# A change to a kernel

A Trainium2 kernel in raw Bass. Each change is traced through the code before it is run; then its result is given, and at the end why.

## The inputs

From the reference program:

~~~python
kernel_name = 'mk_flamingo_gated_d4_seqx_r4_61c94e'
~~~

The reference program's inputs, by name, type and shape:

~~~text
x: float32 [2, 1024, 256]
ctx_1024: float32 [2, 154, 256]
mask_BxS2_bk0: bool [2, 154]
g_xattn: float32 [4]
g_ffn: float32 [4]
L0_xattn_w_q: float32 [256, 256]
L0_xattn_w_k: float32 [256, 256]
L0_xattn_w_v: float32 [256, 256]
L0_ffn_Wr: float32 [256, 8]
L0_ffn_W1: float32 [8, 256, 1024]
L0_ffn_b1: float32 [8, 1024]
L0_ffn_W2: float32 [8, 1024, 256]
L0_ffn_b2: float32 [8, 256]
L1_xattn_ln_x_g: float32 [256]
L1_xattn_ln_x_b: float32 [256]
L1_xattn_ln_l_g: float32 [256]
L1_xattn_ln_l_b: float32 [256]
L1_xattn_q_gamma: float32 [64]
L1_xattn_k_gamma: float32 [64]
L1_xattn_W_q: float32 [256, 256]
L1_xattn_W_kv: float32 [256, 512]
L1_xattn_W_out: float32 [256, 256]
L1_xattn_b_out: float32 [256]
L1_ffn_W1: float32 [8, 256, 512]
L1_ffn_b1: float32 [8, 512]
L1_ffn_W3: float32 [8, 256, 512]
L1_ffn_b3: float32 [8, 512]
L1_ffn_W2: float32 [8, 512, 256]
L1_ffn_b2: float32 [8, 256]
L1_ffn_Wg: float32 [256, 8]
L1_ffn_bg: float32 [8]
L1_ffn_Wf: float32 [256, 256]
L1_ffn_bf: float32 [256]
L2_xattn_w_sim: float32 [768]
L2_xattn_b_sim: float32 [1]
L2_xattn_W_qv: float32 [1024, 256]
L2_xattn_b_qv: float32 [256]
L2_ffn_gate_w: float32 [8, 256]
L2_ffn_gate_b: float32 [8]
L2_ffn_rms_w: float32 [8]
L2_ffn_w1: float32 [8, 256, 512]
L2_ffn_b1: float32 [8, 512]
L2_ffn_w2: float32 [8, 512, 256]
L2_ffn_b2: float32 [8, 256]
L3_xattn_ln_g: float32 [256]
L3_xattn_ln_b: float32 [256]
L3_xattn_Wq: float32 [256, 1024]
L3_xattn_Wkv: float32 [256, 2048]
L3_xattn_Wm: float32 [256, 1024]
L3_xattn_Wo: float32 [1024, 256]
L3_xattn_bo: float32 [256]
L3_ffn_wg: float32 [32, 256]
L3_ffn_w1: float32 [32, 256, 256]
L3_ffn_w2: float32 [32, 256, 256]
L3_ffn_w3: float32 [32, 256, 256]
L3_ffn_sw1: float32 [256, 256]
L3_ffn_sw2: float32 [256, 256]
L3_ffn_sw3: float32 [256, 256]
~~~

## The kernel

This version passes the check below. Parts that the changes do not touch are left out, as marked.

~~~python
from contextlib import ExitStack, contextmanager
import concourse.bass as bass
from concourse import mybir
F32 = mybir.dt.float32
F32R = mybir.dt.float32r
I32 = mybir.dt.int32
U32 = mybir.dt.uint32
ALU = mybir.AluOpType
ACT = mybir.ActivationFunctionType
AX = mybir.AxisListType
P = 128
BATCH, SEQ, D = 2, 1024, 256
TOKENS = BATCH * SEQ
TILES = TOKENS // P
BATCH_TILES = SEQ // P
DC = D // P
# ... lines 17 to 22 left out
    def __init__(self, engine, sem, first=0):
        self.engine, self.sem, self.first, self.n = engine, sem, first, 0
# ... lines 25 to 32 left out
def expert(weights, e):
    return weights[bass.ds(e, 1), :, :].rearrange("a r c -> (a r) c")
# ... lines 35 to 79 left out
def turn_act(act, chip, s, psum, scale=None, bias=None):
# ... lines 81 to 95 left out
    def sb(name, shape, dtype=F32):
        return stack.enter_context(nc.sbuf_tensor(f"{stage}_{name}", shape, dtype))
# ... lines 98 to 100 left out
    def sem(name):
        semaphores.append(nc.alloc_semaphore(name=f"{stage}_{name}"))
        return semaphores[-1]
# ... lines 104 to 112 left out
        sb, _, _ = scope(nc, stack, "chip", clear=False)
        self.x = sb("x", [P, TILES, D])
        self.xt = sb("xt", [P, DC, TOKENS])
# ... lines 116 to 124 left out
        self.before = sb("before", [P, P])
        self.ident = sb("ident", [P, P])
# ... lines 127 to 132 left out
        sb, psum, sem = scope(nc, stack, "setup")
# ... lines 134 to 178 left out
        sb, psum, sem = scope(nc, stack, "l0a")
# ... lines 180 to 183 left out
        xt = sb("xt", [P, 2, DC, P])
# ... lines 185 to 191 left out
        w_loaded, wv_turned, wv_kept, wqk_done, wqk_kept, keys_done, keys_kept = (sem(n) for n in (
            "w_loaded", "wv_turned", "wv_kept", "wqk_done", "wqk_kept", "keys_done", "keys_kept"))
        values_done, values_kept, norm_steps, staged, turned, xt_kept = (sem(n) for n in (
            "values_done", "values_kept", "norm_steps", "staged", "turned", "xt_kept"))
# ... lines 196 to 239 left out
            def run(i, more):
                for u in range(BATCH):
                    pe.wait_ge(xt_kept, i * 2 + (u + 1))
                    for c in range(DC):
                        ins = pe.matmul(pb[:, u, 0:CTX], xt[:, u, c, :], keys[:, c, u * CTX:(u + 1) * CTX],
                                        start=c == 0, stop=c == DC - 1)
                    ins.then_inc(scored, 1)
                if more:
                    turn(i + 1)
                for u in range(BATCH):
                    pe.wait_ge(exped, i * 2 + (u + 1))
                    for c, (row, rows) in enumerate(CHUNKS):
                        ins = pe.transpose(pc[0:rows, u, c * P:(c + 1) * P], probs[:, u, row:row + rows], chip.ident[:])
                    ins.then_inc(probs_turned, 1)
                for u in range(BATCH):
                    pe.wait_ge(probs_kept, i * 4 + (2 * u + 2))
                    for c, (row, rows) in enumerate(CHUNKS):
                        ins = pe.matmul(pd[:, u, 0:D], probs_t[0:rows, u, c, :], values[0:rows, u, c, :],
                                        start=c == 0, stop=c == 1)
                    ins.then_inc(out_done, 1)
# ... lines 260 to 271 left out
            def run(i, more):
                for u in range(BATCH):
                    act.wait_ge(maxed, i * 2 + (u + 1))
                    act.activation(probs[:, u, :], pb[:, u, 0:CTX], ACT.Exp, bias=neg_max[:, u:u + 1],
                                   accum_out=total[:, u:u + 1]).then_inc(exped, 1)
                if more:
                    keep(i + 1)
# ... lines 279 to 294 left out
            def run(i, more):
                for u in range(BATCH):
                    dve.wait_ge(scored, i * 2 + (u + 1))
                    dve.tensor_reduce(neg_max[:, u:u + 1], pb[:, u, 0:CTX], AX.X, ALU.max, negate=True).then_inc(maxed, 1)
                if more:
                    normalize(i + 1)
                for u in range(BATCH):
                    dve.wait_ge(probs_turned, i * 2 + (u + 1))
                    for c, (row, rows) in enumerate(CHUNKS):
                        dve.tensor_copy(probs_t[0:rows, u, c, :], pc[0:rows, u, c * P:(c + 1) * P]).then_inc(probs_kept, 1)
                for u in range(BATCH):
                    t = i + u * BATCH_TILES
                    step = Steps(dve, dve_steps, i * 6 + 3 * u)
                    step(dve.reciprocal(factor[:, u:u + 1], total[:, u:u + 1]))
                    step(dve.tensor_scalar(factor[:, u:u + 1], factor[:, u:u + 1], chip.gates[:, 0:1], None, ALU.mult))
                    dve.wait_ge(out_done, i * 2 + (u + 1))
                    step(dve.scalar_tensor_tensor(tile_of(chip.x, t), pd[:, u, 0:D], factor[:, u:u + 1], tile_of(chip.x, t),
                                                  ALU.mult, ALU.add))
# ... lines 313 to 361 left out
        yield engine.snap(g, min_val=1, max_val=max_tiles)
# ... lines 363 to 367 left out
def l0_ffn(nc, chip, I):
    E, F = 8, 1024
    FC = F // P
    HB = 4
    CB = FC // HB
    MAX_TILES = TILES + E - 1
# ... lines 374 to 377 left out
        sb, psum, sem = scope(nc, stack, "l0f")
        wr = sb("wr", [P, DC, E])
        w1, w2 = sb("w1", [P, 2, DC, F]), sb("w2", [P, 2, FC, D])
# ... lines 381 to 390 left out
        hidden, y_tile = sb("hidden", [P, FC, P]), sb("y_tile", [P, D])
        fetched = sb("fetched", [P, TILES, D])
        p_route = psum("p_route", [P, 512])
        p_xt = psum("p_xt", [P, 512])
        p_hidden = psum("p_hidden", [P, HB, 512])
        p_y = psum("p_y", [P, 512])
# ... lines 397 to 403 left out
        w_loaded = [sem("w_loaded0"), sem("w_loaded1")]
# ... lines 405 to 468 left out
            def turn_rows(loads):
                pe.wait_ge(x_loaded, loads)
                for c in range(DC):
                    ins = pe.transpose(p_xt[:, c * P:(c + 1) * P], x_tile[:, c * P:(c + 1) * P], chip.ident[:])
                ins.then_inc(x_turned, 1)
# ... lines 474 to 560 left out
def l1_ffn(nc, chip, I):
    E, F, K = 8, 512, 2
    FC = F // P
    MAX_TILES = K * TILES + E - 1
# ... lines 565 to 567 left out
    with ExitStack() as stack:
        sb, psum, sem = scope(nc, stack, "l1f")
        wg, wf = sb("wg", [P, DC, E]), sb("wf", [P, DC, D])
        w1, w3, w2 = sb("w1", [P, 2, DC, F]), sb("w3", [P, 2, DC, F]), sb("w2", [P, 2, FC, D])
# ... lines 572 to 584 left out
        h3, h13, hidden, y_tile = sb("h3", [P, FC, P]), sb("h13", [P, FC, P]), sb("hidden", [P, FC, P]), sb("y_tile", [P, D])
# ... lines 586 to 588 left out
        p_xt = psum("p_xt", [P, 512])
        p_h = psum("p_h", [P, 4, 512])
        p_y = psum("p_y", [P, 512])
# ... lines 592 to 599 left out
        w_loaded = [sem("w_loaded0"), sem("w_loaded1")]
# ... lines 601 to 659 left out
        def _(pe):
# ... lines 661 to 676 left out
            def turn_rows(loads):
                pe.wait_ge(x_loaded, loads)
                for c in range(DC):
                    ins = pe.transpose(p_xt[:, c * P:(c + 1) * P], x_tile[:, c * P:(c + 1) * P], chip.ident[:])
                ins.then_inc(x_turned, 1)
# ... lines 682 to 720 left out
        def _(act):
# ... lines 722 to 728 left out
            def run_expert(e, u, reload):
# ... lines 730 to 734 left out
                if reload:
                    done = act.snap(g, min_val=1, max_val=MAX_TILES + 1)
# ... lines 737 to 816 left out
def l2_attention(nc, chip, I):
    with ExitStack() as stack:
        sb, psum, sem = scope(nc, stack, "l2a")
# ... lines 820 to 828 left out
        tile_min, batch_min, shift, sums, inv_sums = sb("tile_min", [P, 2]), sb("batch_min", [1, 2]), sb("shift", [P, 2]), sb("sums", [P, 2]), sb("inv_sums", [P, 2])
# ... lines 830 to 853 left out
        def _(pe):
# ... lines 855 to 900 left out
            def multiply_out(i):
                if i == 0:
                    pe.wait_ge(w_loaded, 16)
                pe.wait_ge(hq_kept, i + 1)
                pe.wait_ge(xhq_kept, i + 1)
                if i >= 2:
                    pe.wait_ge(added, i - 1)
                for u in range(BATCH):
                    tokens = slice((i + u * STEPS) * P, (i + u * STEPS + 1) * P)
                    out = po[:, i % 2, u * D:(u + 1) * D]
                    for c in range(DC):
                        pe.matmul(out, hq_t[:, c, tokens], w[:, 1, c, :], start=c == 0, stop=False)
                    for c in range(DC):
                        ins = pe.matmul(out, xhq_t[:, c, tokens], w[:, 2, c, :], start=False, stop=c == DC - 1)
                ins.then_inc(out_done, 1)
# ... lines 916 to 1073 left out
def l2_ffn(nc, chip, I):
    E, F = 8, 512
    FC = F // P
    BLOCK = 512
    BLOCKS = TOKENS // BLOCK
    with ExitStack() as stack:
        sb, psum, sem = scope(nc, stack, "l2f")
        gate_rows, gate_w = sb("gate_rows", [E, D]), sb("gate_w", [P, DC, E])
        gate_b, rms_w = sb("gate_b", [P, E]), sb("rms_w", [P, E])
        w, w_hi, w_lo = sb("w", [P, 2, 2, DC * F]), sb("w_hi", [P, 2, 2, DC * F], F32R), sb("w_lo", [P, 2, 2, DC * F], F32R)
# ... lines 1084 to 1088 left out
        hidden = sb("hidden", [P, FC, BLOCK])
        hidden_hi, hidden_lo = sb("hidden_hi", [P, 2, FC, BLOCK], F32R), sb("hidden_lo", [P, 2, FC, BLOCK], F32R)
        y, b2_sum = chip.xn, sb("b2_sum", [P, D])
        p_h, p_y, p_s = psum("p_h", [P, FC, 512]), psum("p_y", [P, 2, 512]), psum("p_s", [P, 2, 512])
        turn = TurnSemaphores(sem, "t")
        (loaded, gate_turned, gate_kept, norm_steps, routed, squared, exped, route_steps, h_done, h_kept, pair_kept, y_done, y_kept, added) = (
            sem(n) for n in ("loaded", "gate_turned", "gate_kept", "norm_steps", "routed", "squared", "exped", "route_steps",
                             "h_done", "h_kept", "pair_kept", "y_done", "y_kept", "added"))
        w_hi_made, w_lo_made, x_hi_made, x_lo_made, lo_made, passed = (sem(n) for n in ("w_hi_made", "w_lo_made", "x_hi_made", "x_lo_made", "lo_made", "passed"))
        logits_made = sem("logits_made")
        w_loaded = [sem("w_loaded0"), sem("w_loaded1")]
# ... lines 1100 to 1130 left out
        def _(pe):
# ... lines 1132 to 1145 left out
            def run(i, more):
                first = more
                def make_hidden(n):
                    u, b = n // BLOCKS, n % BLOCKS
                    at = i * (2 * BLOCKS) + n
                    if b == 0:
                        pe.wait_ge(w_lo_made, i * 2 + (u + 1))
                    if first:
                        pe.wait_ge(x_lo_made, b + 1)
                    tokens = slice(b * BLOCK, (b + 1) * BLOCK)
                    for f in range(FC):
                        pe.wait_ge(h_kept, at * FC + (f + 1))
                        for c in range(DC):
                            columns = slice(c * F + f * P, c * F + (f + 1) * P)
                            for part, (a, x) in enumerate(((w_hi, x_hi), (w_hi, x_lo), (w_lo, x_hi))):
                                ins = pe.matmul(p_h[:, f, :], a[:, u, 0, columns], x[:, c, tokens],
                                                start=c == 0 and part == 0, stop=c == DC - 1 and part == 2)
                        ins.then_inc(h_done, 1)
                def multiply_out(n):
                    u, b = n // BLOCKS, n % BLOCKS
                    at = i * (2 * BLOCKS) + n
                    pe.wait_ge(lo_made, at * FC + FC + FC)
                    for bank in range(2):
                        pe.wait_ge(y_kept, at * 2 + (bank + 1))
                        for half in range(2):
                            j = 2 * bank + half
                            for f in range(FC):
                                for part, (h, a) in enumerate(((hidden_hi, w_hi), (hidden_hi, w_lo), (hidden_lo, w_hi))):
                                    ins = pe.matmul(p_y[:, bank, half * D:(half + 1) * D], h[:, n % 2, f, j * P:(j + 1) * P],
                                                    a[:, u, 1, f * D:(f + 1) * D], start=f == 0 and part == 0,
                                                    stop=f == FC - 1 and part == 2)
                        ins.then_inc(y_done, 1)
                make_hidden(0)
                for n in range(2 * BLOCKS):
                    if n + 1 < 2 * BLOCKS:
                        make_hidden(n + 1)
                    multiply_out(n)
# ... lines 1183 to 1208 left out
        def _(dve):
# ... lines 1210 to 1240 left out
            def add_up(i, n):
                b = n % BLOCKS
                for bank in range(2):
                    dve.wait_ge(y_done, i * (4 * BLOCKS) + (2 * n + bank + 2 + 4 * BLOCKS))
                    part = y[:, b * 4 + 2 * bank:b * 4 + 2 * bank + 2, :].rearrange("p t d -> p (t d)")
                    dve.tensor_tensor(part, p_y[:, bank, :], part, ALU.add).then_inc(y_kept, 1)
            def run(i, more):
                for n in range(2 * BLOCKS):
                    at = i * (2 * BLOCKS) + n
                    for f in range(FC):
                        dve.wait_ge(h_kept, at * FC + (f + 1 + FC))
                        dve.tensor_tensor(hidden_lo[:, n % 2, f, :], hidden[:, f, :], hidden_hi[:, n % 2, f, :].bitcast(F32),
                                          ALU.subtract).then_inc(lo_made, 1)
                    if n >= 1:
                        add_up(i, n - 1)
                    if n == 1:
                        split_weights(i * 2 + 1, 1)
                    if n == BLOCKS + 1 and more:
                        split_weights(i * 2 + 2, 0)
                add_up(i, 2 * BLOCKS - 1)
# ... lines 1261 to 1274 left out
HEAD = 64
KEYS = SEQ + CTX
KEY_CHUNKS = 10
BLOCK = 512
# ... lines 1279 to 1288 left out
    row, rows = CHUNKS[c - BATCH_TILES]
# ... lines 1290 to 1302 left out
        self.names, self.done, self.read, self.maxima = names, done, read, maxima
# ... lines 1304 to 1311 left out
class Attention:
    def __init__(self, sb, psum, sem, projected, gate, split=False, out_t=None):
# ... lines 1314 to 1357 left out
    def cycle(self, unit):
        done, read = self.uses_before(unit)
        return Uses(self.order, done, read, unit * 16 + 16)
    def last(self, unit):
        done, read = self.uses_before(unit)
        return Uses(list(FIRST_OUT + LAST_OUT + OWN_FIRST), done, read, 0)
    def epilogue(self, unit):
        done, read = self.uses_before(unit)
# ... lines 1366 to 1372 left out
        self.row, self.ones, self.columns = row, ones, columns
# ... lines 1374 to 1391 left out
    bank = a.side[:, uses.bank(name), :]
# ... lines 1393 to 1397 left out
        ins = pe.transpose(bank[0:8, 0:P], a.maxima[:, h * 8:h * 8 + 8], chip.ident[:])
# ... lines 1399 to 1405 left out
        ins = pe.matmul(bank[:, 0:D], a.out_t[:, 1 - u, t * P:(t + 1) * P], project.w_out(unit), start=True, stop=True)
# ... lines 1407 to 1411 left out
        ins = pe.matmul(bank[:, 0:D], a.out_t[:, u, t * P:(t + 1) * P], project.w_out(unit + 1), start=True, stop=True)
    else:
        ins = project.pe(pe, bank, name, unit, u)
# ... lines 1415 to 1427 left out
        at, end = c * BLOCK, min((c + 1) * BLOCK, KEYS)
        masked = mask is not None and c == 2
        ins = pe.matmul(banks[:, c, 0:end - at], lhs, a.k1[:, u, h, at:end], start=True, stop=not masked)
# ... lines 1431 to 1436 left out
    at = {}
# ... lines 1438 to 1441 left out
        at[name] = 14 + 2 * j
    at["nA"], at["nB"] = 24, 38
    for j, name in enumerate(LAST_OUT):
        at[name] = 28 + 2 * j
    for j, name in enumerate(OWN_FIRST):
        at[name] = 36 + j
    return at
def attention_pe(pe, chip, a, unit, u, uses, project, mask=None, following=True):
    slots = side_slots(bool(a.parts))
    pe.wait_ge(a.k_doubled, unit * 96 + 96)
    before = uses.read
    for bank in range(2):
# ... lines 1454 to 1458 left out
        row, rows = key_chunk(c)
# ... lines 1460 to 1473 left out
        row, rows = key_chunk(c)
# ... lines 1475 to 1488 left out
    for at in range(0, SLOTS_OF_UNIT, a.slots_together):
# ... lines 1490 to 1506 left out
        row, rows = key_chunk(c)
# ... lines 1508 to 1530 left out
def keep_part_act(act, a, uses, name, unit, u):
    if name[0] in "noe":
        return
    bank = a.side[:, uses.bank(name), :]
# ... lines 1535 to 1543 left out
    to, columns = (a.q1 if name[0] == "q" else a.k1), part_columns(name)
# ... lines 1545 to 1547 left out
def keep_part_dve(dve, a, uses, name, unit, u):
    bank = a.side[:, uses.bank(name), :]
# ... lines 1550 to 1567 left out
    columns = part_columns(name)
# ... lines 1569 to 1573 left out
        ins = dve.tensor_tensor(out, bank[hi, 0:columns.stop - columns.start], source[hi, u, h, columns].bitcast(F32), ALU.subtract)
# ... lines 1575 to 1584 left out
def attention_dve(dve, chip, a, unit, u, uses, project, following=True):
# ... lines 1586 to 1633 left out
def attention_sync(sp, a, unit, u, following=True, extra=None):
# ... lines 1635 to 1649 left out
        ins = act.copy(a.out[HEAD:HEAD + 1, 1, n * P:(n + 1) * P], chip.ones[HEAD:HEAD + 1, :])
# ... lines 1651 to 1659 left out
def double_parts(sp, a, unit, u):
    for j, name in enumerate(Q_PARTS):
        sp.wait_ge(a.hi_kept, unit * 10 + 2 * (j + 1))
        columns = part_columns(name)
# ... lines 1664 to 1669 left out
def first_maxima_pe(pe, chip, a, project, mask=None):
# ... lines 1671 to 1710 left out
def l1_attention(nc, chip, I):
    PAIRS = 2
    INNER = 2 * HEAD * PAIRS
    HEADS = 2 * PAIRS
    CT = 2 * BATCH
    SCALE = HEAD ** -0.5
    OFF = 1e30
    with ExitStack() as kept_stack:
        sb, _, sem = scope(nc, kept_stack, "l1a")
# ... lines 1720 to 1727 left out
        with ExitStack() as stack:
            sb, psum, sem = scope(nc, stack, "l1p")
            w = sb("w", [P, DC, 3 * INNER])
            rows_in, columns = sb("rows_in", [10, P]), sb("columns", [P, 10])
# ... lines 1732 to 1736 left out
            sums, inv, half, value = (sb(n, [P, TILES + CT, 2 * HEADS]) for n in ("sums", "inv", "half", "value"))
# ... lines 1738 to 1860 left out
            def _(dve):
# ... lines 1862 to 1873 left out
                for k in range(CT):
                    rows = tile_rows(TILES + k)
                    dve.tensor_scalar(c_stage[0:rows, k, :], chip.ctx[0:rows, k // 2, k % 2, :], c_mean[0:rows, k:k + 1],
                                      c_inv[0:rows, k:k + 1], ALU.subtract, ALU.mult).then_inc(c_staged, 1)
# ... lines 1878 to 1891 left out
                for t in range(TILES + CT):
                    rows, first = tile_rows(t), 0 if t < TILES else INNER
                    part = qk[0:rows, t, first:2 * INNER].rearrange("p (h d) -> p h d", d=HEAD)
                    dve.tensor_tensor(part, part, spread(inv[0:rows, t, first // HEAD:2 * HEADS], HEAD), ALU.mult).then_inc(scaled, 1)
        with ExitStack() as stack:
# ... lines 1897 to 1902 left out
            def source_of(name, pair, b):
                columns = part_columns(name)
# ... lines 1905 to 1907 left out
            def keep_hi_act(act, unit, u, n):
                if 2 <= n < 7:
                    name = Q_PARTS[n - 2]
                    to = a.q1 if name[0] == "q" else a.k1
                    for h in range(2):
                        hi, _ = head_rows(h)
                        act.copy(to[hi, u, h, part_columns(name)], source_of(name, unit // 2, u)[hi]).then_inc(a.hi_kept, 1)
# ... lines 1915 to 1921 left out
            def keep_lo_dve(dve, unit, u, n):
# ... lines 1923 to 1926 left out
                for h in range(2):
                    hi, other = head_rows(h)
                    columns = part_columns(name)
# ... lines 1930 to 1980 left out
def l3_attention(nc, chip, I):
    PAIRS = 8
    INNER = 2 * HEAD * PAIRS
    SCALE = HEAD ** -0.5
    with ExitStack() as stack:
        sb, psum, sem = scope(nc, stack, "l3a")
# ... lines 1987 to 1993 left out
        loaded, norm_steps, gb_made, ln_turned, ln_kept, w_loaded, wo_loaded = (sem(n) for n in (
            "loaded", "norm_steps", "gb_made", "ln_turned", "ln_kept", "w_loaded", "wo_loaded"))
        block = stack.enter_context(nc.Block())
        def load_weights(sp, pair):
            for k, (name, at) in enumerate((("L3_xattn_Wq", 0), ("L3_xattn_Wkv", 0), ("L3_xattn_Wkv", INNER), ("L3_xattn_Wm", 0))):
                sp.dma_start(w[:, k, :, :], I[name].rearrange("(c p) n -> p c n", p=P)[:, :, bass.ds(pair * P + at, P)]).then_inc(w_loaded, 16)
        def load_w_out(sp, pair):
            sp.dma_start(wo[:], I["L3_xattn_Wo"][bass.ds(pair * P, P), :]).then_inc(wo_loaded, 16)
        def project_pe(pe, bank, name, unit, u):
            if name == "q0" and u == 0:
                first = isinstance(unit, int) and unit == 0
                pe.wait_ge(w_loaded, 64 if first else unit * 32 + 96)
# ... lines 2006 to 2059 left out
        def _(pe):
            pe.sem_inc(a.pv_done, a.pt_slots)
            pe.wait_ge(loaded, 48)
            pe.transpose(a.side[:, 0, 0:2 * DC], ln_rows[:], chip.ident[0:2 * DC, 0:2 * DC]).then_inc(ln_turned, 1)
# ... lines 2064 to 2073 left out
        def _(act):
            attention_start_act(act, chip, a)
            act.wait_ge(ln_turned, 1)
            act.copy(ln[:], a.side[:, 0, 0:2 * DC]).then_inc(ln_kept, 1)
# ... lines 2078 to 2085 left out
        def _(dve):
# ... lines 2087 to 2092 left out
            dve.sem_inc(a.lo_made, a.exp_slots)
# ... lines 2094 to 2111 left out
def l3_ffn(nc, chip, I, out):
    E, F, K = 32, 256, 4
    G, KEPT_GROUPS = 8, 4
    FC = F // P
    CAP = TOKENS * K * 5 // (E * 4)
    SLOTS_USED = E * CAP
    PIECES = ((0, P), (P, P), (2 * P, CAP - 2 * P))
    FAR = 65536.0
    TOKEN_AT, WEIGHTS_AT, ROW = D, D + 4, D + 4 + E
    CLEAR = 8
    CLEARS = SLOTS_USED // (P * CLEAR)
    slots_x = nc.dram_tensor("l3f_slots_x", [SLOTS_USED + K * TOKENS, ROW], F32, kind="Internal").ap()
    sums = nc.dram_tensor("l3f_sums", [TOKENS + P * CLEAR, D], F32, kind="Internal").ap()
    with ExitStack() as stack:
# ... lines 2126 to 2132 stand in the diff
        scores, chosen, product = (sb(n, [P, TILES, E]) for n in ("scores", "chosen", "product"))
        picked = [sb(f"picked{k}", [P, TILES, E]) for k in range(K)]
        groups, group_pick, group_kept, group_order = (sb(n, [P, TILES, G]) for n in ("groups", "group_pick", "group_kept", "group_order"))
        order = sb("order", [P, TILES, E])
        restart, bases, rank, upto = (sb(n, [P, E, TILES]) for n in ("restart", "bases", "rank", "upto"))
# ... lines 2138 to 2162 stand in the diff
                    (slots[bass.ds(e * CAP + last, n), :], rows[0:n, u, 2, :]))
        def load_rows(sp, e, u):
# ... lines 2165 to 2175 stand in the diff
            for w, name in ((sw1, "L3_ffn_sw1"), (sw3, "L3_ffn_sw3"), (sw2, "L3_ffn_sw2")):
                sp.dma_start(w[:], I[name].rearrange("(c p) f -> p c f", p=P)).then_inc(s_loaded, 16)
            sp.wait_ge(zeroed, 2)
            for n in range(CLEARS):
                rows = slots_x[n * P * CLEAR:(n + 1) * P * CLEAR, :].rearrange("(p n) d -> p (n d)", p=P)
                sp.dma_start(rows, empty[:].rearrange("p n d -> p (n d)")).then_inc(cleared, 16)
            sp.dma_start(sums[TOKENS:TOKENS + P * CLEAR, :].rearrange("(p n) d -> p n d", p=P), empty[:, :, 0:D]).then_inc(based, 16)
            for u in range(2):
                load_expert(sp, u, u)
            sp.wait_ge(placed, K)
            sp.wait_ge(scattered, 16 * K * TILES)
            for u in range(2):
# ... lines 2188 to 2199 stand in the diff
            for b in range(BATCH):
                sp.dma_start(out[b], sums[b * SEQ:(b + 1) * SEQ, :]).then_inc(copied, 16)
# ... lines 2202 to 2208 stand in the diff
            pool.iota(empty[:, :, TOKEN_AT], [[1, CLEAR]], base=TOKENS, channel_multiplier=CLEAR, **iota).then_inc(zeroed, 1)
            routing_constants(pool, constants, order[:], restart[:], None, ascending=False)
            pool.iota(group_order[:], [[0, TILES], [-1, G]], base=G, channel_multiplier=0, **iota).then_inc(constants, 1)
            pool.iota(bases[:], [[CAP, E], [0, TILES]], base=0, channel_multiplier=0, **iota).then_inc(constants, 1)
            pool.iota(spare[:], [[TOKENS, K], [P, TILES]], base=SLOTS_USED, channel_multiplier=1, **iota).then_inc(constants, 1)
            pool.memset(x_ext[:, :, TOKEN_AT:WEIGHTS_AT], 0.0).then_inc(constants, 1)
            pool.wait_ge(constants, 6)
            pool.iota(x_ext[:, :, TOKEN_AT], [[P, TILES]], base=0, channel_multiplier=1, **iota).then_inc(constants, 1)
# ... lines 2217 to 2219 left out
            pool.tensor_tensor(x_ext[:, :, WEIGHTS_AT:ROW], probs[:], spread(total[:], E), ALU.mult).then_inc(weighed, 1)
# ... lines 2221 to 2224 left out
            for k in range(K):
                pool.wait_ge(placed, k + 1)
                for t in range(TILES):
# ... lines 2228 to 2239 stand in the diff
            experts(pool, run)
        @block.tensor
        def _(pe):
            pe.wait_ge(loaded, 16)
            for c in range(DC):
                ins = pe.transpose(p_y[:, 0, c * E:(c + 1) * E], wg_rows[:, c * P:(c + 1) * P], chip.ident[0:E, 0:E])
            ins.then_inc(wg_turned, 1)
            for t in range(TILES):
# ... lines 2248 to 2250 left out
                for c in range(DC):
                    ins = pe.transpose(p_h[:, t % TURN_BANKS, c * P:(c + 1) * P], x_ext[:, t, c * P:(c + 1) * P], chip.ident[:])
                ins.then_inc(turn.turned, 1)
            pe.wait_ge(wg_kept, 1)
            for t in range(TILES):
                pe.wait_ge(turn.turned_read, t + 1)
                for c in range(DC):
                    ins = pe.matmul(p_y[:, 1, t * E:(t + 1) * E], chip.xt[:, c, t * P:(t + 1) * P], wg[:, c, :],
                                    start=c == 0, stop=c == DC - 1)
            ins.then_inc(routed, 1)
            def shared_block(b):
                pe.wait_ge(z_kept, b * FC)
                for f in range(FC):
                    for k, w in ((0, sw1), (2, sw3)):
                        for c in range(DC):
                            ins = pe.matmul(p_h[:, k + f, :], w[:, c, f * P:(f + 1) * P], chip.xt[:, c, b * 512:(b + 1) * 512],
                                            start=c == 0, stop=c == DC - 1)
                    ins.then_inc(z_done, 1)
                for t in range(4):
                    at = 4 * b + t
                    pe.wait_ge(z_kept, (b + 1) * FC)
                    if at >= 2:
                        pe.wait_ge(z_added, at - 1)
                    for f in range(FC):
                        ins = pe.matmul(p_xt[:, t % 2, 0:D], z_hidden[:, f, t * P:(t + 1) * P], sw2[:, f, :],
                                        start=f == 0, stop=f == FC - 1)
                    ins.then_inc(z_out, 1)
            pe.wait_ge(chose, 1)
            rhs = chosen[:].rearrange("p t e -> p e t")
            pe.matmul(p_y[:, 0, :].rearrange("p (e t) -> p e t", e=E), chip.before[:], rhs, start=True, stop=True)
            pe.matmul(p_y[:, 1, :].rearrange("p (e t) -> p e t", e=E), chip.ones[:], rhs, start=True, stop=True).then_inc(ranked, 1)
# ... lines 2282 to 2318 stand in the diff
            act.wait_ge(route_steps, 2)
            act.activation(scores[:], scores[:], ACT.Exp).then_inc(exped, 1)
            act.wait_ge(route_steps, 5)
            act.copy(probs[:], scores[:]).then_inc(probs_kept, 1)
            for b in range(4):
                for f in range(FC):
                    act.wait_ge(z_done, b * FC + f + 1)
# ... lines 2326 to 2337 stand in the diff
            dve.wait_ge(wg_turned, 1)
            dve.tensor_copy(wg[:], p_y[:, 0, 0:DC * E].rearrange("p (c e) -> p c e", c=DC)).then_inc(wg_kept, 1)
            for t in range(TILES):
                dve.tensor_scalar(x_ext[:, t, 0:D], chip.x[:, t, :], chip.mean[:, t:t + 1], chip.inv_std[:, t:t + 1],
                                  ALU.subtract, ALU.mult).then_inc(turn.staged, 1)
            dve.wait_ge(routed, 1)
            step = Steps(dve, route_steps)
            p_logits = p_y[:, 1, :].rearrange("p (t e) -> p t e", e=E)
            step(dve.tensor_reduce(best[:], p_logits, AX.X, ALU.max))
            step(dve.tensor_tensor(scores[:], p_logits, spread(best[:], E), ALU.subtract))
# ... lines 2348 to 2358 left out
            step(dve.tensor_tensor(scores[:].rearrange("p t (g n) -> p (t g) n", g=G), scores[:].rearrange("p t (g n) -> p (t g) n", g=G),
                                   spread(group_kept[:].rearrange("p t g -> p (t g)"), E // G), ALU.subtract))
# ... lines 2361 to 2374 left out
            step(dve.tensor_scalar(upto[:], rank[:], float(CAP), FAR, ALU.is_ge, ALU.mult))
            step(dve.tensor_tensor(rank[:], rank[:], upto[:], ALU.add))
            step(dve.tensor_tensor(rank[:], rank[:], bases[:], ALU.add))
            for k in range(K):
# ... lines 2379 to 2387 left out
                dve.sem_inc(placed, 1)
            for b in range(4):
                for f in range(FC):
                    dve.wait_ge(z_silu_kept, b * FC + f + 1)
                    if b >= 1:
                        dve.wait_ge(z_out, 4 * b)
                    dve.tensor_tensor(z_hidden[:, f, :], z_silu[:, f, :], p_h[:, 2 + f, :], ALU.mult).then_inc(z_kept, 1)
                for t in range(4 * b, 4 * b + 4):
# ... lines 2396 to 2437 stand in the diff
        setup(nc, chip, I)
        l0_attention(nc, chip, I)
        l0_ffn(nc, chip, I)
# ... lines 2441 to 2451 left out
    arrays, I = {}, {}
# ... lines 2453 to 2455 left out
        I[name] = nc.dram_tensor(f"in_{name}", a.shape, mybir.dt.from_np(a.dtype), kind="ExternalInput").ap()
# ... lines 2457 to 2460 left out
~~~

## The check

Each version is built for the chip and then run in the instruction-level simulator with its race detector on. The run must end, and the outputs must be finite and agree with the reference within bounds. A version can fail by a data race, a semaphore race, a deadlock, NaN or inf, wrong values, a read of memory that it has not written, or a refusal by the build. The simulator fills memory that was never written with NaN and refuses most reads of bytes that still belong to an earlier tile. The race detector takes semaphore waits and drains, with what follows from them, as order. Queue order serves between TensorE's matmuls and transposes, except in the row-tile case below; on another engine it does not order a compute instruction's write after an earlier compute instruction's read, whatever the distance. It also counts as data races, when nothing orders them, two engines on one PSUM bank and 32-partition quadrant, reads included; two matmuls from different row tiles of one tiling mode into one bank and quadrant; and two Pool instructions in which different Q7 cores both read or both write the same 16 partitions, the cores being counted from each operand's start partition. A wait on an engine's compute instruction covers its earlier compute instructions. Most reads of SBUF or PSUM bytes last written under another tensor's name are refused, padding included.

## Change 1, to the kernel above

~~~diff
--- before.py
+++ after.py
@@ -2126,7 +2126,8 @@
         sb, psum, sem = scope(nc, stack, "l3f")
         wg_rows, wg = sb("wg_rows", [E, D]), sb("wg", [P, DC, E])
         sw1, sw3, sw2 = sb("sw1", [P, DC, F]), sb("sw3", [P, DC, F]), sb("sw2", [P, FC, D])
-        w1, w3, w2 = sb("w1", [P, 2, DC, F]), sb("w3", [P, 2, DC, F]), sb("w2", [P, 2, FC, D])
+        w = sb("w", [P, 2, 3, DC * F])
+        w_hi, w_lo = sb("w_hi", [P, 2, 3, DC, F], F32R), sb("w_lo", [P, 2, 3, DC, F], F32R)
         empty = sb("empty", [P, CLEAR, ROW])
         x_ext = sb("x_ext", [P, TILES, ROW])
         probs = sb("probs", [P, TILES, E])
@@ -2138,25 +2139,30 @@
         best, total = sb("best", [P, TILES]), sb("total", [P, TILES])
         weight, place, fits, spare = (sb(n, [P, K, TILES]) for n in ("weight", "place", "fits", "spare"))
         scatter_index = sb("scatter_index", [P, K, TILES], I32)
-        token_index, row_weight = sb("token_index", [P, 2, 3], I32), sb("row_weight", [P, 2, 3])
+        token_index, row_weight = sb("token_index", [P, 4, 3], I32), sb("row_weight", [P, 4, 3])
         z_silu, z_hidden = sb("z_silu", [P, FC, 512]), sb("z_hidden", [P, FC, 512])
-        x_rows, xt = sb("x_rows", [P, 2, 3, ROW]), sb("xt", [P, 2, DC, CAP])
+        x_rows = sb("x_rows", [P, 2, 3, ROW])
+        xt_hi, xt_lo = sb("xt_hi", [P, 2, DC, CAP], F32R), sb("xt_lo", [P, 2, DC, CAP], F32R)
         silu, hidden, y_rows = sb("silu", [P, FC, CAP]), sb("hidden", [P, FC, CAP]), sb("y_rows", [P, 2, 3, D])
+        hidden_hi, hidden_lo = sb("hidden_hi", [P, 2, FC, CAP], F32R), sb("hidden_lo", [P, 2, FC, CAP], F32R)
         p_xt, p_h, p_y = psum("p_xt", [P, DC, 512]), psum("p_h", [P, 4, 512]), psum("p_y", [P, 2, 512])
         turn = TurnSemaphores(sem, "t")
         (loaded, s_loaded, zeroed, cleared, constants, norm_steps, wg_turned, wg_kept, routed, exped, chose, ranked, route_steps,
-         placed, scattered, z_done, z_silu_kept, z_kept, z_out, z_added, x_turned, xt_kept, h_done, silu_kept, h_kept, y_done,
+         placed, scattered, z_done, z_silu_kept, z_kept, z_out, z_added, x_turned, h_done, silu_kept, h_kept, y_done,
          y_kept, y_free, summed, based, copied, meta_kept, weighed, probs_kept, taken) = (sem(n) for n in (
             "loaded", "s_loaded", "zeroed", "cleared", "constants", "norm_steps", "wg_turned", "wg_kept", "routed", "exped", "chose",
             "ranked", "route_steps", "placed", "scattered", "z_done", "z_silu_kept", "z_kept", "z_out", "z_added", "x_turned",
-            "xt_kept", "h_done", "silu_kept", "h_kept", "y_done", "y_kept", "y_free", "summed", "based", "copied", "meta_kept",
+            "h_done", "silu_kept", "h_kept", "y_done", "y_kept", "y_free", "summed", "based", "copied", "meta_kept",
             "weighed", "probs_kept", "taken"))
+        w13_hi_made, w13_lo_made, w2_hi_made, w2_lo_made, x_hi_made, x_lo_made, hi_made, lo_made = (sem(n) for n in (
+            "w13_hi_made", "w13_lo_made", "w2_hi_made", "w2_lo_made", "x_hi_made", "x_lo_made", "hi_made", "lo_made"))
         w_loaded = [sem("w_loaded0"), sem("w_loaded1")]
         x_loaded = [sem("x_loaded0"), sem("x_loaded1")]
         block = stack.enter_context(nc.Block())
         def load_expert(sp, e, u):
-            for w, name, inner in ((w1, "L3_ffn_w1", DC), (w3, "L3_ffn_w3", DC), (w2, "L3_ffn_w2", FC)):
-                sp.dma_start(w[:, u, :, :], expert(I[name], e).rearrange("(c p) f -> p c f", p=P)).then_inc(w_loaded[u], 16)
+            for k, (name, inner) in enumerate((("L3_ffn_w1", F), ("L3_ffn_w3", F), ("L3_ffn_w2", D))):
+                sp.dma_start(w[:, u, k, :].rearrange("p (c f) -> p c f", f=inner),
+                             expert(I[name], e).rearrange("(c p) f -> p c f", p=P)).then_inc(w_loaded[u], 16)
         def slot_rows(slots, rows, e, u):
             last, n = PIECES[2]
             return ((slots[bass.ds(e * CAP, 2 * P), :].rearrange("(t p) d -> p t d", p=P), rows[:, u, 0:2, :]),
@@ -2165,11 +2171,19 @@
             for dram, rows in slot_rows(slots_x, x_rows, e, u):
                 sp.dma_start(rows, dram).then_inc(x_loaded[u], 16)
         def experts(engine, run):
-            with engine.Fori(0, E // 2 - 1) as i:
-                for u in range(2):
-                    run(i * 2 + u, u, i, True)
-            for u in range(2):
-                run(E - 2 + u, u, E // 2 - 1, False)
+            for c in range(4):
+                run(0, c)
+            with engine.Fori(1, E // 4 - 1) as i:
+                for c in range(4):
+                    run(i, c)
+            for c in range(4):
+                run(E // 4 - 1, c)
+        def has(i, c, back=0):
+            return not isinstance(i, int) or i * 4 + c >= back
+        def more(i, c, ahead):
+            return not isinstance(i, int) or i * 4 + c + ahead < E
+        def loads(i, c):
+            return i * 2 + (c // 2 + 1)
         @block.sync
         def _(sp):
             sp.dma_start(wg_rows[:], I["L3_ffn_wg"]).then_inc(loaded, 16)
@@ -2188,12 +2202,14 @@
                 load_rows(sp, u, u)
             sp.wait_ge(z_added, TILES)
             sp.dma_start(sums[0:TOKENS, :].rearrange("(t p) d -> p t d", p=P), chip.x[:]).then_inc(based, 16)
-            def run(e, u, i, more):
-                if more:
+            def run(i, c):
+                e, u = i * 4 + c, c % 2
+                if more(i, c, 2):
                     sp.wait_ge(x_turned, e + 1)
                     sp.wait_ge(meta_kept, e + 1)
                     load_rows(sp, e + 2, u)
-                    sp.wait_ge(y_done, e * 3 + 4)
+                    sp.wait_ge(w13_lo_made, e + 1)
+                    sp.wait_ge(w2_lo_made, e + 1)
                     load_expert(sp, e + 2, u)
             experts(sp, run)
             sp.wait_ge(summed, 48 * E)
@@ -2202,7 +2218,6 @@
             sp.wait_ge(copied, 16 * BATCH)
         @block.gpsimd
         def _(pool):
-            pool.sem_inc(y_free, 2)
             iota = dict(allow_small_or_imprecise_dtypes=True)
             pool.memset(empty[:], 0.0).then_inc(zeroed, 1)
             pool.wait_ge(zeroed, 1)
@@ -2228,12 +2243,13 @@
                     pool.indirect_dma_start(slots_x, bass.IndirectOffsetOnAxis(scatter_index[:, k, t:t + 1], 0), x_ext[:, t, :], None
                                             ).then_inc(scattered, 16)
             pool.wait_ge(based, 32)
-            def run(e, u, i, more):
+            def run(i, c):
+                e = i * 4 + c
                 pool.wait_ge(meta_kept, e + 1)
-                pool.wait_ge(y_kept, e * 3 + 4)
+                pool.wait_ge(y_kept, e * 3 + 3)
                 pool.sem_inc(taken, 1)
                 for j, (at, n) in enumerate(PIECES):
-                    pool.indirect_dma_start(sums, bass.IndirectOffsetOnAxis(token_index[0:n, u, j:j + 1], 0), y_rows[0:n, u, j, :], None,
+                    pool.indirect_dma_start(sums, bass.IndirectOffsetOnAxis(token_index[0:n, c, j:j + 1], 0), y_rows[0:n, c % 2, j, :], None,
                                             compute_op=ALU.add).then_inc(summed, 16)
                 pool.wait_ge(summed, e * 48 + 48)
                 pool.sem_inc(y_free, 1)
@@ -2282,37 +2298,49 @@
             pe.wait_ge(s_loaded, 48)
             for b in range(4):
                 shared_block(b)
-            def turn_rows(e, u, i):
-                pe.wait_ge(x_loaded[u], i * 32 + 32)
-                pe.wait_ge(xt_kept, e * DC + 1)
-                for c in range(DC):
+            def turn_rows(i, c):
+                pe.wait_ge(x_loaded[c % 2], loads(i, c) * 32)
+                for d in range(DC):
                     for j, (at, n) in enumerate(PIECES):
-                        ins = pe.transpose(p_xt[:, c, at:at + n], x_rows[0:n, u, j, c * P:(c + 1) * P], chip.ident[0:n, 0:n])
+                        ins = pe.transpose(p_xt[:, d, at:at + n], x_rows[0:n, c % 2, j, d * P:(d + 1) * P], chip.ident[0:n, 0:n])
                 ins.then_inc(x_turned, 1)
-            def run(e, u, i, more):
-                pe.wait_ge(w_loaded[u], i * 48 + 48)
-                pe.wait_ge(xt_kept, e * DC + (DC + 1))
-                pe.wait_ge(h_kept, e * FC + 1)
-                for f in range(FC):
-                    for k, w in ((0, w1), (2, w3)):
-                        for c in range(DC):
-                            ins = pe.matmul(p_h[:, k + f, 0:CAP], w[:, u, c, f * P:(f + 1) * P], xt[:, u, c, :],
-                                            start=c == 0, stop=c == DC - 1)
-                    ins.then_inc(h_done, 1)
-                if more or u == 0:
-                    turn_rows(e + 1, 1 - u, i + u)
-                pe.wait_ge(y_kept, e * 3 + 1)
-                for f, j in ((0, 0), (0, 2), (1, 0), (1, 2), (0, 1), (1, 1)):
+            def make_hidden(u, f):
+                for k in range(2):
+                    columns = slice(f * P, (f + 1) * P)
+                    for d in range(DC):
+                        for part, (a, x) in enumerate(((w_hi, xt_hi), (w_hi, xt_lo), (w_lo, xt_hi))):
+                            ins = pe.matmul(p_h[:, 2 * k + f, 0:CAP], a[:, u, k, d, columns], x[:, u, d, :],
+                                            start=d == 0 and part == 0, stop=d == DC - 1 and part == 2)
+                ins.then_inc(h_done, 1)
+            def multiply_out(e, u, earlier):
+                pe.wait_ge(lo_made, e * 2 + 2)
+                pe.wait_ge(w2_lo_made, e + 1)
+                if earlier:
+                    pe.wait_ge(y_kept, e * 3)
+                for j in (0, 2, 1):
                     at, n = PIECES[j]
-                    pe.wait_ge(h_kept, e * FC + (f + 2))
-                    ins = pe.matmul(p_y[0:n, j // 2, j % 2 * D:j % 2 * D + D], hidden[:, f, at:at + n], w2[:, u, f, :],
-                                    start=f == 0, stop=f == FC - 1)
-                    if f == FC - 1:
-                        ins.then_inc(y_done, 1)
+                    for f in range(FC):
+                        for part, (h, a) in enumerate(((hidden_hi, w_hi), (hidden_hi, w_lo), (hidden_lo, w_hi))):
+                            ins = pe.matmul(p_y[0:n, j // 2, j % 2 * D:j % 2 * D + D], h[:, u, f, at:at + n], a[:, u, 2, f, :],
+                                            start=f == 0 and part == 0, stop=f == FC - 1 and part == 2)
+                    ins.then_inc(y_done, 1)
+            def run(i, c):
+                e, u = i * 4 + c, c % 2
+                pe.wait_ge(w13_lo_made, e + 1)
+                pe.wait_ge(x_lo_made, e + 1)
+                if has(i, c, 1):
+                    pe.wait_ge(h_kept, e * 2 - 1)
+                make_hidden(u, 0)
+                if more(i, c, 1):
+                    turn_rows(i, c + 1)
+                if has(i, c, 1):
+                    multiply_out(e - 1, 1 - u, has(i, c, 2))
+                    pe.wait_ge(h_kept, e * 2)
+                make_hidden(u, 1)
             pe.wait_ge(z_added, TILES)
-            pe.sem_inc(y_done, 1)
-            turn_rows(0, 0, 0)
+            turn_rows(0, 0)
             experts(pe, run)
+            multiply_out(E - 1, 1, True)
         @block.scalar
         def _(act):
             turn_act(act, chip, turn, p_h)
@@ -2326,12 +2354,57 @@
                     if b >= 1:
                         act.wait_ge(z_kept, (b - 1) * FC + f + 1)
                     act.activation(z_silu[:, f, :], p_h[:, f, :], ACT.Silu).then_inc(z_silu_kept, 1)
-            def run(e, u, i, more):
-                for f in range(FC):
-                    act.wait_ge(h_done, e * FC + (f + 1))
-                    act.wait_ge(h_kept, e * FC + 1)
-                    act.activation(silu[:, f, :], p_h[:, f, 0:CAP], ACT.Silu).then_inc(silu_kept, 1)
+            def keep_silu(e, f, earlier):
+                act.wait_ge(h_done, e * 2 + (f + 1))
+                if earlier:
+                    act.wait_ge(h_kept, e * 2 + (f - 1))
+                act.activation(silu[:, f, :], p_h[:, f, 0:CAP], ACT.Silu).then_inc(silu_kept, 1)
+            def keep_hidden(e, u, f, earlier):
+                act.wait_ge(h_kept, e * 2 + (f + 1))
+                if earlier:
+                    act.wait_ge(y_done, e * 3 - 3)
+                act.copy(hidden_hi[:, u, f, :], hidden[:, f, :]).then_inc(hi_made, 1)
+            def keep_x(e, u):
+                act.wait_ge(x_turned, e + 1)
+                act.copy(xt_hi[:, u, :, :], p_xt[:, :, 0:CAP]).then_inc(x_hi_made, 1)
+            def keep_w13(i, c):
+                act.wait_ge(w_loaded[c % 2], loads(i, c) * 48)
+                act.copy(w_hi[:, c % 2, 0:2, :, :].rearrange("p k c f -> p (k c f)"), w[:, c % 2, 0:2, :].rearrange("p k n -> p (k n)")
+                         ).then_inc(w13_hi_made, 1)
+            def keep_w2(u):
+                act.copy(w_hi[:, u, 2, :, :].rearrange("p c f -> p (c f)"), w[:, u, 2, :]).then_inc(w2_hi_made, 1)
+            def weigh_rows(i, c, e, earlier):
+                act.wait_ge(meta_kept, e + 1)
+                if earlier:
+                    act.wait_ge(y_free, e - 1)
+                for j, done in ((2, 2), (0, 3), (1, 3)):
+                    rows = PIECES[j][1]
+                    act.wait_ge(y_done, e * 3 + done)
+                    act.mul(y_rows[0:rows, c % 2, j, :], p_y[0:rows, j // 2, j % 2 * D:j % 2 * D + D], row_weight[0:rows, c, j:j + 1]
+                            ).then_inc(y_kept, 1)
+            def run(i, c):
+                e, u = i * 4 + c, c % 2
+                if has(i, c, 1):
+                    keep_silu(e - 1, 1, has(i, c, 2))
+                if more(i, c, 1):
+                    keep_w13(i, c + 1)
+                if has(i, c, 1):
+                    keep_hidden(e - 1, 1 - u, 1, has(i, c, 3))
+                keep_silu(e, 0, has(i, c, 1))
+                keep_hidden(e, u, 0, has(i, c, 2))
+                if more(i, c, 1):
+                    keep_x(e + 1, 1 - u)
+                if has(i, c, 1):
+                    weigh_rows(i, (c + 3) % 4, e - 1, has(i, c, 3))
+                if more(i, c, 1):
+                    keep_w2(1 - u)
+            keep_w13(0, 0)
+            keep_w2(0)
+            keep_x(0, 0)
             experts(act, run)
+            keep_silu(E - 1, 1, True)
+            keep_hidden(E - 1, 1, 1, True)
+            weigh_rows(E // 4 - 1, 3, E - 1, True)
         @block.vector
         def _(dve):
             row_statistics(dve, chip, norm_steps, 0, chip.x)
@@ -2396,42 +2469,49 @@
                     dve.wait_ge(z_out, t + 1)
                     dve.scalar_tensor_tensor(chip.x[:, t, :], p_xt[:, t % 2, 0:D], chip.gates[:, 7:8], chip.x[:, t, :],
                                              ALU.mult, ALU.add).then_inc(z_added, 1)
-            def keep_xt(e, u):
-                dve.wait_ge(x_turned, e + 1)
-                for c in range(DC):
-                    dve.tensor_copy(xt[:, u, c, :], p_xt[:, c, 0:CAP]).then_inc(xt_kept, 1)
-            def keep_meta(e, u, free):
-                dve.wait_ge(x_turned, e + 1)
-                dve.wait_ge(y_free, free)
+            def split_w13(e, u):
+                dve.wait_ge(w13_hi_made, e + 1)
+                dve.tensor_tensor(w_lo[:, u, 0:2, :, :].rearrange("p k c f -> p (k c f)"), w[:, u, 0:2, :].rearrange("p k n -> p (k n)"),
+                                  w_hi[:, u, 0:2, :, :].rearrange("p k c f -> p (k c f)").bitcast(F32), ALU.subtract).then_inc(w13_lo_made, 1)
+            def split_w2(e, u):
+                dve.wait_ge(w2_hi_made, e + 1)
+                dve.tensor_tensor(w_lo[:, u, 2, :, :].rearrange("p c f -> p (c f)"), w[:, u, 2, :],
+                                  w_hi[:, u, 2, :, :].rearrange("p c f -> p (c f)").bitcast(F32), ALU.subtract).then_inc(w2_lo_made, 1)
+            def split_x(e, u):
+                dve.wait_ge(x_hi_made, e + 1)
+                dve.tensor_tensor(xt_lo[:, u, :, :], p_xt[:, :, 0:CAP], xt_hi[:, u, :, :].bitcast(F32), ALU.subtract).then_inc(x_lo_made, 1)
+            def keep_meta(e, u, c, earlier):
                 rows = PIECES[2][1]
                 of_expert = bass.ds(e + WEIGHTS_AT, 1)
-                dve.tensor_copy(token_index[:, u, 0:2], x_rows[:, u, 0:2, TOKEN_AT])
-                dve.tensor_copy(token_index[0:rows, u, 2:3], x_rows[0:rows, u, 2, TOKEN_AT:TOKEN_AT + 1])
-                dve.tensor_copy(row_weight[:, u, 0:2], x_rows[:, u, 0:2, of_expert].rearrange("p j a -> p (j a)"))
-                dve.tensor_copy(row_weight[0:rows, u, 2:3], x_rows[0:rows, u, 2, of_expert]).then_inc(meta_kept, 1)
-            def run(e, u, i, more):
-                for f in range(FC):
-                    dve.wait_ge(silu_kept, e * FC + (f + 1))
-                    dve.wait_ge(y_done, e * 3 + 1)
-                    dve.tensor_tensor(hidden[:, f, :], silu[:, f, :], p_h[:, 2 + f, 0:CAP], ALU.mult).then_inc(h_kept, 1)
-                if more or u == 0:
-                    keep_xt(e + 1, 1 - u)
-                dve.wait_ge(y_free, e + 1)
-                dve.wait_ge(y_done, e * 3 + 3)
-                rows = PIECES[2][1]
-                dve.wait_ge(meta_kept, e + 1)
-                dve.tensor_scalar(y_rows[0:rows, u, 2, :], p_y[0:rows, 1, 0:D], row_weight[0:rows, u, 2:3], None, ALU.mult).then_inc(y_kept, 1)
-                dve.wait_ge(y_done, e * 3 + 4)
-                for j in range(2):
-                    dve.tensor_scalar(y_rows[:, u, j, :], p_y[:, 0, j * D:(j + 1) * D], row_weight[:, u, j:j + 1], None, ALU.mult
-                                      ).then_inc(y_kept, 1)
-                if more or u == 0:
-                    keep_meta(e + 1, 1 - u, e + 2)
-            for counted in (xt_kept, h_kept, y_kept):
-                dve.sem_inc(counted, 1)
-            keep_xt(0, 0)
-            keep_meta(0, 0, 1)
+                if earlier:
+                    dve.wait_ge(y_free, e - 3)
+                dve.tensor_copy(token_index[:, c, 0:2], x_rows[:, u, 0:2, TOKEN_AT])
+                dve.tensor_copy(token_index[0:rows, c, 2:3], x_rows[0:rows, u, 2, TOKEN_AT:TOKEN_AT + 1])
+                dve.tensor_copy(row_weight[:, c, 0:2], x_rows[:, u, 0:2, of_expert].rearrange("p j a -> p (j a)"))
+                dve.tensor_copy(row_weight[0:rows, c, 2:3], x_rows[0:rows, u, 2, of_expert]).then_inc(meta_kept, 1)
+            def make_hidden(e, u, f):
+                dve.wait_ge(silu_kept, e * 2 + (f + 1))
+                dve.tensor_tensor(hidden[:, f, :], silu[:, f, :], p_h[:, 2 + f, 0:CAP], ALU.mult).then_inc(h_kept, 1)
+                dve.wait_ge(hi_made, e * 2 + (f + 1))
+                dve.tensor_tensor(hidden_lo[:, u, f, :], hidden[:, f, :], hidden_hi[:, u, f, :].bitcast(F32), ALU.subtract
+                                  ).then_inc(lo_made, 1)
+            def run(i, c):
+                e, u = i * 4 + c, c % 2
+                if has(i, c, 1):
+                    make_hidden(e - 1, 1 - u, 1)
+                if more(i, c, 1):
+                    split_w13(e + 1, 1 - u)
+                make_hidden(e, u, 0)
+                if more(i, c, 1):
+                    split_x(e + 1, 1 - u)
+                    keep_meta(e + 1, 1 - u, (c + 1) % 4, has(i, c, 3))
+                    split_w2(e + 1, 1 - u)
+            split_w13(0, 0)
+            split_w2(0, 0)
+            split_x(0, 0)
+            keep_meta(0, 0, 0, False)
             experts(dve, run)
+            make_hidden(E - 1, 1, 1)
 def build(nc, I, out):
     with ExitStack() as stack:
         chip = Chip(nc, stack)
~~~

### Trace

1. Hunks, in order.
 - SBUF: `w1, w3, w2` become `w` [P,2,3,512], plus F32R `w_hi`, `w_lo`.
 - `token_index`, `row_weight` grow to 4 slots. `xt` becomes `xt_hi`, `xt_lo`. `hidden_hi`, `hidden_lo` are new.
 - Semaphores: `xt_kept` goes and eight are added.
 - `load_expert` fills `w[:, u, k, :]`.
 - `experts` becomes four peeled trips, `Fori(1, 7)`, four peeled trips. `has`, `more`, `loads` are new.
 - SP reloads after the split semaphores.
 - Pool loses `sem_inc(y_free, 2)` and uses slot c of the metadata.
 - PE: three-part F32R products, with `multiply_out` one expert late.
 - ACT: all hi copies and the row weighting.
 - DVE: subtractions, hidden product, metadata.

2. Space. CAP = 2048·4·5/128 = 320. Bytes per partition in l3f:
 - wg_rows+wg 1280, sw 6144, w/w_hi/w_lo 36864, empty 9344, x_ext 18688, probs 2048.
 - scores group 6144, picked 8192, four group tensors 2048, order 2048, restart group 8192, best/total 128.
 - weight group 1024, scatter_index 256, token/row_weight 96, z 8192, x_rows 7008.
 - xt pair 10240, silu+hidden 5120, y_rows 6144, hidden pair 10240.
 - Sum 149440, about 146 KiB; growth about 39 KiB. The usable size is about 208 KiB. `chip.x` and `chip.xt` take 32 KiB and `chip.xn` probably 16. The other chip declarations are left out, so the total cannot be formed. About 62 KiB is available to chip. PSUM stays at 2+4+2 = 8 banks.

3. Shapes. DC·F = FC·D = 512, so the rearrange with `f=inner` fits all three weights. `a[:, u, 2, f, :]` has 256 columns = D. The `(k c f)` view is contiguous. `p_h` output is 320 fp32, within one bank. `xt_lo` has one PSUM and one SBUF input, legal for DVE; the other subtractions have two SBUF inputs that both start at partition 0. Does the loop variable `w` in `_(sp)` hide the tensor? `load_expert` is defined outside and closes over the outer `w`; in `shared_block` it is local to that function.

4. Load counts. Expert e = 4i+c is load e//2+1 of slot e%2; `loads` gives 2i+c//2+1. For c+1 = 4 it gives 2i+3, expert 4i+4, slot 0: equal. Final trip i=7, c=1: `more(7,1,2)` is 31<32, loading 31; c=2 stops. Every expert is loaded once.

5. Weight buffers. `load_expert(e+2)` overwrites `w[u]` after `w13_lo_made` and `w2_lo_made` reach e+1. Those DVE reads wait on `w13_hi_made` and `w2_hi_made`, hence ACT's reads are covered too. The old `w_loaded[u]` wait is also past, so no increment mixes. `keep_w2` has no load wait of its own, but `keep_w13` for the same expert waited for all 48.

6. Can `keep_w13(e+1)` overwrite `w_hi[1-u]` while PE reads it for e-1? ACT has just passed `keep_silu(e-1, 1)`, with `h_done` ≥ 2e, the last hidden product of e-1. DVE's read of that slot precedes it through `w13_lo_made`. `split_w13` inherits this through `w13_hi_made`. For `w_hi[.., 2]`, `weigh_rows(e-1)` waits `y_done` ≥ 3e before `keep_w2`, which covers `multiply_out(e-1)`.

7. Removed `xt_kept`: does PE overwrite `p_xt` too early? `run(e)` waits `x_lo_made` ≥ e+1 before `turn_rows(e+1)`; the subtraction there follows ACT's copy. `split_x` waits `x_hi_made`, so ACT and DVE never share the bank unordered. `xt_hi[1-u]` is written after `h_done` 2e, past its last reader. For e=0, `z_added` ≥ 16 covers the shared-block reads of `p_xt` and `p_h`.

8. `p_h`: f=0 writes banks 0 and 2 after `h_kept` ≥ 2e-1, the product (e-1,0). f=1 writes banks 1 and 3 after `h_kept` ≥ 2e, the product (e-1,1). DVE's product waited for the silu, so ACT's read is inside the chain.

9. `hidden[:, f, :]`: DVE rewrites what its own subtraction read, and queue order does not order that. For f=0: `lo(e-1,0)` precedes `split_x(e)`, whose `x_lo_made` PE awaits, then `h_done`, `silu_kept`, DVE. For f=1: `multiply_out(e-1)` awaits `lo_made` ≥ 2e before `make_hidden(e,1)`. Both are ordered. `silu[f]` awaits `h_kept` ≥ 2e+f-1, exactly product (e-1,f).

10. `hidden_hi[u]`: `y_done` ≥ 3e-3 equals all three of expert e-2. The flag is `has(...,2)` for e, and `has(...,3)` for e-1. `hidden_lo[u]` follows through `hi_made`. The immediate DVE read of fresh `hidden` is ordered by `h_kept` → ACT → `hi_made`.

11. `p_y`: order j = 0, 2, 1. ACT reads j=2 in bank 1 at `y_done` 3e+2 while PE writes bank 0 only. It reads bank 0 at 3e+3. The next expert waits `y_kept` ≥ 3e+3. Groups j=0 and j=1 in bank 0 are sequential, so the second start cannot damage an open sum.

12. Metadata and rows. Slot c is rewritten for e' after `y_free` ≥ e'-3, i.e. expert e'-4 scattered; the flag is e' ≥ 4. `y_rows` for e awaits `y_free` ≥ e-1, expert e-2. Slot (c+3)%4 is (e-1)%4 and its parity is 1-u. `keep_meta` lost its `x_turned` wait, but `split_x` just before it reaches `x_turned` through ACT. Pool's `y_kept` ≥ 3e+3 matches the removal of the initial increment.

13. Deadlock, first trips. ACT: w13(0), w2(0), x(0), w13(1), silu(0,0), hi(0,0), x(1), w2(1). PE: turn 0, hidden(0,0), turn 1, hidden(0,1). DVE: splits, meta 0, w13(1), product (0,0), x(1), meta 1, w2(1). Trip 1: silu(0,1), w13(2), hi(0,1); expert 2's load needs only w2_lo of 0. PE: hidden(1,0), turn 2, out(0). Progress everywhere. A middle trip e=9: `keep_meta(10)` needs expert 6 scattered, weighed in ACT trip 7; `weigh_rows(8)` needs expert 6 as well. Last: PE out(31), ACT silu/hi (31,1), weigh 31, DVE product (31,1): all waits met, giving `summed` 48·32.

14. Values. hi·hi + hi·lo + lo·hi is the scheme l2_ffn already uses; routing is finished before it. `act.mul` with a [P,1] operand maps to ACTIVATE's per-partition scale, which the Trainium skill's "ScalarE: Activation LUTs" page allows.

15. Weighing. No unordered access, count mismatch or cycle was found. Riskiest is `turn_rows` without `xt_kept`, closed by `pe.wait_ge(x_lo_made, e + 1)`. What remains is the unseen chip space and how the builder takes the `act.mul` scale and subtracted register expressions. The forecast is that it passes.

Verdict before the run: it passes the check (chance of passing: 83 in 100).

### Result

The version passed the check. It also gave the right result on a Trainium2 chip.

## Why change 1 passed

A near version failed with a data race:

~~~text
PsumBankConflict: PSUM bank conflict (core 0): Activation READ(l3f_p_y) and the earlier PE WRITE(l3f_p_y) both use PSUM bank 6, partitions 0-31, and nothing orders them: the earlier instruction is PE instruction #10225 and engine Activation is only synchronized with PE instructions through #10213.
Prior Instruction I-18176 :  PE Matmult out=[dt.float32@l3f_p_y_set+256:[[1024, 128], [1, 256]]] in=[dt.float32r@l3f_w_hi_set+1280:[[3072, 128], [1, 256]], dt.float32r@l3f_hidden_lo_set+448:[[1280, 128], [1, 128]]] start_tensor_calc=False stop_tensor_calc=True tile_size=(128, 128) tile_position=(0, 0)  update:S[l3f_y_done]++1
[cut]
~~~

From that version to this one:

~~~diff
--- before.py
+++ after.py
@@ -2378,7 +2378,7 @@
                 if earlier:
                     act.wait_ge(y_free, e - 1)
-                for n, j in enumerate((0, 2, 1)):
+                for j, done in ((2, 2), (0, 3), (1, 3)):
                     rows = PIECES[j][1]
-                    act.wait_ge(y_done, e * 3 + (n + 1))
+                    act.wait_ge(y_done, e * 3 + done)
                     act.mul(y_rows[0:rows, c % 2, j, :], p_y[0:rows, j // 2, j % 2 * D:j % 2 * D + D], row_weight[0:rows, c, j:j + 1]
                             ).then_inc(y_kept, 1)
~~~

The easiest place to break was the read of `p_y` by ACT. PE fills pieces in the order `for j in (0, 2, 1)`, and `j // 2` puts pieces 0 and 1 in one bank and piece 2 in the other. Piece 0's completion therefore does not free its bank, because piece 1 is still to be written beside it.

`for j, done in ((2, 2), (0, 3), (1, 3))` keeps this right. Piece 2 is read at `y_done` 3e+2, while PE can write only the other bank. Pieces 0 and 1 are read at 3e+3, after PE's last write for that expert. The next expert's writes wait for `y_kept`.

The near version read piece 0 at 3e+1. Its message names PE #10225 writing `l3f_p_y_set+256`, the columns of piece 1, in bank 6. Each piece takes FC·3 = 6 matmuls, so #10213 is 12 back: the last matmul of piece 0. The ACT instruction has no id in the message. It is likely the `act.mul` on piece 0, since that wait gives exactly this synchronization.

The deciding rule stands in the message and in the Trainium skill's "PSUM — Partial Sum Buffer": two engines may not use one bank and quadrant unordered, even at disjoint columns. The passing version also ran correctly on a chip; the near version on a chip is not run.

The trace in hindsight. The forecast was right. Step 11 decided it: it named the fill order, the bank of each piece and the counts 3e+2 and 3e+3, exactly where the near version fails.

Step 13 is false in "expert 2's load needs only w2_lo of 0". SP also waits there for `x_turned`, `meta_kept` and `w13_lo_made`, each at 1. All are reached by the work placed before the first trip, so the absence of a deadlock stands.

Step 2 guessed 16 KiB for `chip.xn` and rested on left-out chip declarations. The build settles that the space suffices, and that the `act.mul` scale and the subtracted register expressions are accepted.

To carry over. When one engine fills several pieces of one PSUM bank and quadrant and another reads them piece by piece, check that each read waits for the last write there, not just for the piece it reads, or that the writes still to come wait for the read, and recheck this against the fill order when the reader moves to another engine.
